# A change to a kernel

A Trainium2 kernel in Tile for eight cores. Each change is traced through the code before it is run; then its result is given, and at the end why.

## The inputs

From the reference program:

~~~python
kernel_name = 'mk_conv_preact_d4_conv_nchw256_r4_dbd8c4'
~~~

The reference program's inputs, by name, type and shape, before any split over the cores:

~~~text
x: bfloat16 [8, 64, 56, 56]
L0_conv_w1: bfloat16 [12, 64]
L0_conv_b1: bfloat16 [12]
L0_conv_w2: bfloat16 [576, 12]
L0_conv_b2: bfloat16 [576]
L0_conv_ws: bfloat16 [9, 64]
L0_conv_bs: bfloat16 [9]
L0_conv_fn_std: bfloat16 [576]
L1_conv_Wq: bfloat16 [8, 64]
L1_conv_bq: bfloat16 [8]
L1_conv_Wk: bfloat16 [8, 64]
L1_conv_bk: bfloat16 [8]
L1_conv_Wv: bfloat16 [64, 64]
L1_conv_bv: bfloat16 [64]
L2_conv_weight: bfloat16 [64, 64, 3, 3]
L2_conv_bias: bfloat16 [64]
L3_conv_q_w: bfloat16 [16, 64]
L3_conv_k_w: bfloat16 [16, 64]
L3_conv_v_w: bfloat16 [64, 64]
~~~

## The kernel

This version passes the check below.

~~~python
from contextlib import ExitStack
from concourse import bass, mybir
BF = mybir.dt.bfloat16
F32 = mybir.dt.float32
ALU = mybir.AluOpType
ACT = mybir.ActivationFunctionType
AX = mybir.AxisListType
C = 64
HH = 56
NT = HH * HH
NH = NT // 2
CH = 4
CW = 7 * HH
def input_shard_spec():
    return {"x": (("core_a", "core_b", "hbm"), None, None, None)}
def kernel(tc, ins, outs):
    nc = tc.nc
    V, S, G, T, SY = nc.vector, nc.scalar, nc.gpsimd, nc.tensor, nc.sync
    out = outs[0]
    x = ins["x"]
    with ExitStack() as st:
        ET = mybir.EngineType
        st.enter_context(tc.manual_schedule(engines={ET.DVE, ET.PE, ET.Activation, ET.Pool, ET.SP}))
        cp = st.enter_context(tc.sbuf_pool(name="const", bufs=1))
        wk = st.enter_context(tc.sbuf_pool(name="work", bufs=1))
        ap_ = st.enter_context(tc.sbuf_pool(name="attn", bufs=3))
        pre = ExitStack()
        ep = pre.enter_context(tc.sbuf_pool(name="early", bufs=1))
        zp = pre.enter_context(tc.sbuf_pool(name="zp", bufs=4))
        pp = pre.enter_context(tc.psum_pool(name="pp", bufs=4))
        psum = {"f": lambda dt=F32, w=512: pp.tile([128, w], dt, name="pt", tag="pt")}
        psum["d"] = None
        def acc():
            return pp.tile([128, 512], F32, name="acc", tag="acc")
        def sm(dt=F32, w=512):
            return psum["f"](dt, w)
        def ct(shape, dt, name):
            return cp.tile(shape, dt, name=name)
        xr = ep.tile([128, 57, HH], BF, name="xr")
        xf = x.rearrange("b c h w -> (b c) h w")
        SY.dma_start(out=xr[0:64, 1:29, :], in_=xf[:, 0:28, :])
        S.dma_start(out=xr[64:128, 0:28, :], in_=xf[:, 0:28, :])
        SY.dma_start(out=xr[0:64, 29:57, :], in_=xf[:, 28:56, :])
        S.dma_start(out=xr[64:128, 28:56, :], in_=xf[:, 28:56, :])
        ones128 = ct([128, 128], BF, "ones128")
        V.memset(ones128[:], 1.0)
        ident = ct([128, 128], BF, "ident")
        G.affine_select(out=ident[:], in_=ones128[:], pattern=[[-1, 128]], compare_op=ALU.is_equal,
                        fill=0.0, base=0, channel_multiplier=1)
        junk = ct([1, 4], F32, "junk")
        S.activation(out=junk[:, 0:1], in_=ones128[0:1, 0:1], func=ACT.Sqrt)
        ws_n = ct([9, C], BF, "ws_n")
        bs_n = ct([9, 1], BF, "bs_n")
        w1_n = ct([12, 2, C], BF, "w1_n")
        w2_n = ct([C, 9, 12], BF, "w2_n")
        b1_t = ct([12, 1], BF, "b1_t")
        b2_t = ct([128, 9], BF, "b2_t")
        fn_t = ct([128, 9], BF, "fn_t")
        G.dma_start(out=ws_n[:], in_=ins["L0_conv_ws"][:, :])
        G.dma_start(out=bs_n[:], in_=ins["L0_conv_bs"].rearrange("(k o) -> k o", o=1))
        S.dma_start(out=w2_n[:], in_=ins["L0_conv_w2"].rearrange("(c k) m -> c k m", k=9))
        SY.dma_start(out=w1_n[:], in_=ins["L0_conv_w1"][:, :].unsqueeze(1).broadcast_to([12, 2, C]))
        SY.dma_start(out=b1_t[:], in_=ins["L0_conv_b1"].rearrange("(k o) -> k o", o=1))
        for nm, t in (("L0_conv_b2", b2_t), ("L0_conv_fn_std", fn_t)):
            src = ins[nm].rearrange("(c k) -> c k", k=9)
            G.dma_start(out=t[0:64, :], in_=src)
            G.dma_start(out=t[64:128, :], in_=src)
        wc_n = ct([C, C, 9], BF, "wc_n")
        S.dma_start(out=wc_n[:], in_=ins["L2_conv_weight"].rearrange("o i u v -> o i (u v)"))
        wq1_n = ct([8, 2, C], BF, "wq1_n")
        wk1_n = ct([8, 2, C], BF, "wk1_n")
        bq1_t = ct([8, 1], BF, "bq1_t")
        bk1_t = ct([8, 1], BF, "bk1_t")
        wv1_n = ct([C, 2, C], BF, "wv1_n")
        bv1_t = ct([128, 1], BF, "bv1_t")
        b2c_t = ct([128, 1], BF, "b2c_t")
        wq_n = ct([16, 2, C], BF, "wq_n")
        wk_n = ct([16, 2, C], BF, "wk_n")
        wv_n = ct([C, 2, C], BF, "wv_n")
        SY.dma_start(out=wk1_n[:], in_=ins["L1_conv_Wk"][:, :].unsqueeze(1).broadcast_to([8, 2, C]))
        SY.dma_start(out=bq1_t[:], in_=ins["L1_conv_bq"].rearrange("(k o) -> k o", o=1))
        SY.dma_start(out=wv1_n[:], in_=ins["L1_conv_Wv"][:, :].unsqueeze(1).broadcast_to([C, 2, C]))
        SY.dma_start(out=wq1_n[:], in_=ins["L1_conv_Wq"][:, :].unsqueeze(1).broadcast_to([8, 2, C]))
        SY.dma_start(out=bk1_t[:], in_=ins["L1_conv_bk"].rearrange("(k o) -> k o", o=1))
        for h in range(2):
            SY.dma_start(out=bv1_t[64 * h:64 * h + 64, :], in_=ins["L1_conv_bv"].rearrange("(k o) -> k o", o=1))
            SY.dma_start(out=b2c_t[64 * h:64 * h + 64, :], in_=ins["L2_conv_bias"].rearrange("(k o) -> k o", o=1))
        SY.dma_start(out=wq_n[:], in_=ins["L3_conv_q_w"][:, :].unsqueeze(1).broadcast_to([16, 2, C]))
        SY.dma_start(out=wk_n[:], in_=ins["L3_conv_k_w"][:, :].unsqueeze(1).broadcast_to([16, 2, C]))
        SY.dma_start(out=wv_n[:], in_=ins["L3_conv_v_w"][:, :].unsqueeze(1).broadcast_to([C, 2, C]))
        V.memset(xr[0:64, 0:1, :], 0.0)
        V.memset(xr[64:128, 56:57, :], 0.0)
        bmask = ct([128, 128], BF, "bmask")
        V.memset(bmask[:], 0.0)
        V.memset(bmask[0:64, 0:64], 1.0)
        V.memset(bmask[64:128, 64:128], 1.0)
        ones1 = ct([1, 128], F32, "ones1")
        V.memset(ones1[:], 1.0)
        nhalf = ct([128, 1], F32, "nhalf")
        V.memset(nhalf[:], -0.5)
        er = ct([1, 2], F32, "er")
        V.memset(er[:, 0:1], 0.0)
        V.memset(er[:, 1:2], 1e-5)
        wst2 = ct([128, 2, 9], BF, "wst2")
        V.memset(wst2[:], 0.0)
        swid = ct([128, 128], BF, "swid")
        V.tensor_copy(out=swid[:, 0:64], in_=ident[:, 64:128])
        V.tensor_copy(out=swid[:, 64:128], in_=ident[:, 0:64])
        gm = ct([128, 128], F32, "gm")
        tA = ct([128, 128], BF, "tA")
        V.tensor_tensor(out=tA[:], in0=ident[:], in1=swid[:], op=ALU.add)
        tAv = tA[:].rearrange("p (n t) -> p n t", t=2)
        gmv = gm[:].rearrange("p (n t) -> p n t", t=2)
        V.tensor_tensor(out=tAv[:, :, 0], in0=tAv[:, :, 0], in1=tAv[:, :, 1], op=ALU.add)
        V.tensor_scalar(out=gmv, in0=tAv[:, :, 0].unsqueeze(2).broadcast_to([128, 64, 2]), scalar1=0.25,
                        scalar2=None, op0=ALU.mult)
        cm = ct([9, 9], F32, "cm")
        V.tensor_scalar(out=cm[:], in0=ident[0:9, 0:9], scalar1=-1.0 / 9.0, scalar2=None, op0=ALU.add)
        ones512 = ct([128, 512], BF, "ones512")
        G.memset(ones512[:], 1.0)
        def fill(n):
            if n:
                p = sm() if psum["d"] is None else psum["d"]
                for _ in range(n):
                    T.matmul(out=p[:], lhsT=ones128[:], rhs=ones512[:], start=True, stop=True)
        ws_f = ct([9, 2, C], F32, "ws_f")
        V.tensor_copy(out=ws_f[:], in_=ws_n[:].unsqueeze(1).broadcast_to([9, 2, C]))
        bs_f = ct([9, 1], F32, "bs_f")
        V.tensor_copy(out=bs_f[:], in_=bs_n[:])
        pw = sm()
        T.matmul(out=pw[:, 0:9], lhsT=ws_f[:].rearrange("k t c -> k (t c)"), rhs=cm[:], start=True, stop=True)
        T.matmul(out=pw[0:1, 16:25], lhsT=bs_f[:], rhs=cm[:], start=True, stop=True)
        for h in range(2):
            r = slice(64 * h, 64 * h + 64)
            V.tensor_copy(out=wst2[r, h, :], in_=pw[r, 0:9])
        bsr = ct([1, 26, 9], BF, "bsr")
        bsr2 = ct([1, 26, 9], BF, "bsr2")
        bsc = ct([1, 9], F32, "bsc")
        V.tensor_copy(out=bsc[:], in_=pw[0:1, 16:25])
        V.tensor_copy(out=bsr[:], in_=bsc[:].unsqueeze(1).broadcast_to([1, 26, 9]))
        V.tensor_tensor(out=bsr2[:], in0=bsc[:].unsqueeze(1).broadcast_to([1, 26, 9]), in1=bsr[:], op=ALU.subtract)
        tp = ep.tile([128, 57, HH + 2], BF, name="tp")
        t0 = ep.tile([128, 57, HH], BF, name="t0")
        G.memset(tp[:, :, 0:1], 0.0)
        G.memset(tp[:, :, HH + 1:HH + 2], 0.0)
        EK = ct([128, 9, 2, C], BF, "EK")
        G.memset(EK[:], 0.0)
        snc = ep.tile([128, NH], BF, name="snc")
        G.memset(snc[:], 0.0)
        G.tensor_copy(out=EK[0:18], in_=ident[0:18, 0:18].rearrange("p (h k) -> p k h", h=2).unsqueeze(3)
                      .broadcast_to([18, 9, 2, C]))
        p1 = sm(BF, 1024)
        T.transpose(out=p1[:, 0:12], in_=w1_n[:].rearrange("k t c -> k (t c)"), identity=ident[0:12, 0:12])
        w1T = ct([128, 12], BF, "w1T")
        S.activation(out=w1T[:], in_=p1[:, 0:12], func=ACT.Copy, scale=0.5)
        w2T = ct([12, 9, 2, C], BF, "w2T")
        p2 = sm(BF, 1024)
        for k in range(9):
            T.transpose(out=p2[0:12, 64 * k:64 * k + 64], in_=w2_n[:, k, :], identity=ident[0:64, 0:64])
        for h in range(2):
            S.activation(out=w2T[:, :, h, :], in_=p2[0:12, 0:576].rearrange("m (k c) -> m k c", k=9), func=ACT.Copy)
        def gn_stats(stats, tag, fills, mid=None):
            fill(fills[0])
            pg = sm()
            T.matmul(out=pg[:, 0:2], lhsT=ones1[:], rhs=er[:], start=True, stop=False)
            mv = wk.tile([128, 2], F32, name="mv" + tag)
            V.bn_aggr(out=mv[:], in_=stats[:].rearrange("p a b -> p (a b)"))
            V.scalar_tensor_tensor(out=mv[:, 1:2], in0=mv[:, 0:1], scalar=mv[:, 0:1], in1=mv[:, 1:2],
                                   op0=ALU.mult, op1=ALU.add)
            T.matmul(out=pg[:, 0:2], lhsT=gm[:], rhs=mv[:], start=False, stop=True)
            fill(fills[1])
            g2 = wk.tile([128, 2], F32, name="g2" + tag)
            V.tensor_copy(out=g2[:], in_=pg[:, 0:2])
            var = wk.tile([128, 1], F32, name="var" + tag)
            V.scalar_tensor_tensor(out=var[:], in0=g2[:, 0:1], scalar=g2[:, 0:1], in1=g2[:, 1:2],
                                   op0=ALU.mult, op1=ALU.subtract, reverse1=True)
            V.tensor_scalar(out=var[:], in0=var[:], scalar1=1e-5, scalar2=None, op0=ALU.max)
            a = wk.tile([128, 1], F32, name="a" + tag)
            G.tensor_tensor(out=a[:], in0=var[:], in1=nhalf[:], op=ALU.pow)
            if mid is not None:
                mid()
            return g2[:, 0:1], a, mv
        def norm(eng, dst, src, m, a, r=slice(0, 128)):
            eng.tensor_scalar(out=dst, in0=src, scalar1=m[r], scalar2=a[r, 0:1], op0=ALU.subtract, op1=ALU.mult)
        def mean_norm(m, a, mv, tag):
            mn = wk.tile([128, 1], BF, name="mn" + tag)
            V.tensor_scalar(out=mn[:], in0=mv[:, 0:1], scalar1=m, scalar2=a[:, 0:1], op0=ALU.subtract, op1=ALU.mult)
            return mn
        wct = wc_n[:].rearrange("o i k -> o k i")
        wneg = ct([C, 9, C], BF, "wneg")
        wtern = ct([C, 9, 2, C], BF, "wtern")
        def tern_a():
            V.tensor_scalar(out=wneg[:], in0=wct, scalar1=-0.05, scalar2=-1.0, op0=ALU.is_lt, op1=ALU.mult)
        def tern_b():
            V.scalar_tensor_tensor(out=wtern[:, :, 0, :], in0=wct, scalar=0.05, in1=wneg[:], op0=ALU.is_gt, op1=ALU.add)
        xa = xr[:, 1:57:2, :]
        st0 = wk.tile([128, CH, 6], F32, name="st0")
        for ch in range(CH):
            V.bn_stats(out=st0[:, ch, :], in_=xa[:, 7 * ch:7 * ch + 7, :])
        m0, a0, mv0 = gn_stats(st0, "0", (4, 5), tern_a)
        b0 = wk.tile([128, 1], F32, name="b0")
        V.scalar_tensor_tensor(out=b0[:], in0=m0, scalar=-1.0, in1=a0[:], op0=ALU.mult, op1=ALU.mult)
        x0a = ep.tile([128, 28, HH], BF, name="x0a")
        norm(V, x0a[:], xa, m0, a0)
        x0f = x0a[:].rearrange("p a b -> p (a b)")
        mn0 = mean_norm(m0, a0, mv0, "0")
        S.activation(out=tp[:, 0:29, 1:HH + 1], in_=xr[:, 0:29, :], func=ACT.Identity, scale=a0[:, 0:1], bias=b0[:, 0:1])
        G.tensor_scalar(out=t0[:], in0=xr[:], scalar1=a0[:, 0:1], scalar2=b0[:, 0:1], op0=ALU.mult, op1=ALU.add)
        pst = acc()
        T.matmul(out=pst[:, 0:234], lhsT=ones128[0:1, :], rhs=bsr[:].rearrange("p t k -> p (t k)"), start=True, stop=False)
        for t in range(13):
            n = min(128, NH - 128 * t)
            T.matmul(out=pst[0:n, 18 * t:18 * t + 18], lhsT=x0f[:, 128 * t:128 * t + n],
                     rhs=wst2[:].rearrange("p h k -> p (h k)"), start=False, stop=False)
        T.matmul(out=pst[:, 0:234], lhsT=ones128[0:1, :], rhs=bsr2[:].rearrange("p t k -> p (t k)"), start=False, stop=True)
        pm = acc()
        T.matmul(out=pm[0:12, 0:1], lhsT=w1T[:], rhs=mn0[:], start=True, stop=True)
        norm(V, tp[:, 29:57, 1:HH + 1], xr[:, 29:57, :], m0, a0)
        g0 = float(2.0 ** 0.5 / 3.0)
        sT = ep.tile([128, 26, 9], F32, name="sT")
        S.activation(out=sT[:], in_=pst[:, 0:234].rearrange("p (t k) -> p t k", k=9), func=ACT.Square)
        y1 = wk.tile([12, 1], BF, name="y1")
        V.tensor_scalar(out=y1[:], in0=pm[0:12, 0:1], scalar1=b1_t[:, 0:1], scalar2=0.0, op0=ALU.add, op1=ALU.max)
        fill(3)
        py = acc()
        for k in range(9):
            T.matmul(out=py[:, k:k + 1], lhsT=w2T[:, k].rearrange("m t c -> m (t c)"), rhs=y1[:], start=True, stop=True)
        ssq = wk.tile([128, 26], F32, name="ssq")
        V.tensor_reduce(out=ssq[:], in_=sT[:], axis=AX.X, op=ALU.add)
        S.activation(out=ssq[:], in_=ssq[:], func=ACT.Sqrt, scale=0.125 / (g0 * g0))
        y2 = wk.tile([128, 9], F32, name="y2")
        V.tensor_tensor(out=y2[:], in0=py[:, 0:9], in1=b2_t[:], op=ALU.add)
        yst = wk.tile([128, 6], F32, name="yst")
        V.bn_stats(out=yst[:], in_=y2[:])
        V.tensor_scalar(out=ssq[:], in0=ssq[:], scalar1=1e-10 / g0, scalar2=None, op0=ALU.add)
        V.reciprocal(out=ssq[:], in_=ssq[:])
        sn = ep.tile([128, 13, 18], BF, name="sn")
        V.tensor_tensor(out=sn[:].rearrange("p t (h k) -> p (t h) k", h=2),
                        in0=pst[:, 0:234].rearrange("p (t k) -> p t k", k=9),
                        in1=ssq[:].unsqueeze(2).broadcast_to([128, 26, 9]), op=ALU.mult)
        ymv = wk.tile([128, 2], F32, name="ymv")
        V.bn_aggr(out=ymv[:], in_=yst[:])
        ysd = wk.tile([128, 1], F32, name="ysd")
        V.tensor_scalar(out=ysd[:], in0=ymv[:, 1:2], scalar1=9.0 / 8.0, scalar2=0.0, op0=ALU.mult, op1=ALU.max)
        S.activation(out=ysd[:], in_=ysd[:], func=ACT.Sqrt)
        fill(7)
        prs = []
        for q in range(4):
            n0, n1 = 4 * q, min(13, 4 * q + 4)
            pr = sm()
            prs.append(pr)
            for t in range(n0, n1):
                n = min(128, NH - 128 * t)
                T.matmul(out=pr[0:18, 128 * (t - n0):128 * (t - n0) + n], lhsT=sn[0:n, t, :],
                         rhs=ident[0:n, 0:n], start=True, stop=True)
            w = min(NH, 512 * (q + 1)) - 512 * q
            if q % 2 == 0:
                S.activation(out=snc[0:18, 512 * q:512 * q + w], in_=pr[0:18, 0:w], func=ACT.Copy)
            else:
                V.tensor_copy(out=snc[0:18, 512 * q:512 * q + w], in_=pr[0:18, 0:w])
        G.memset(t0[0:64, 0:1, :], 0.0)
        G.memset(t0[64:128, 56:57, :], 0.0)
        G.memset(tp[0:64, 0:1, :], 0.0)
        G.memset(tp[64:128, 56:57, :], 0.0)
        DT = [1, 4, 7, 6]
        AT = [0, 2, 3, 5, 8]
        sbc = ep.tile([128, 4, NH], BF, name="sbc")
        zd = ep.tile([128, 4, 28, HH], BF, name="zd")
        for i, k in enumerate(DT):
            for h in range(2):
                SY.dma_start(out=sbc[64 * h:64 * h + 64, i, :],
                             in_=snc[9 * h + k:9 * h + k + 1, :].unsqueeze(1).broadcast_to([1, 64, NH]))
        V.tensor_scalar(out=ysd[:], in0=ysd[:], scalar1=1e-10, scalar2=None, op0=ALU.add)
        V.reciprocal(out=ysd[:], in_=ysd[:])
        V.tensor_scalar(out=y2[:], in0=y2[:], scalar1=ymv[:, 0:1], scalar2=ysd[:, 0:1], op0=ALU.subtract, op1=ALU.mult)
        cf = wk.tile([128, 9], BF, name="cf")
        V.tensor_tensor(out=cf[:], in0=y2[:], in1=fn_t[:], op=ALU.mult)
        DG = ep.tile([128, 9, 128], BF, name="DG")
        V.tensor_tensor(out=DG[:], in0=swid[:].unsqueeze(1).broadcast_to([128, 9, 128]),
                        in1=cf[:].unsqueeze(2).broadcast_to([128, 9, 128]), op=ALU.mult)
        def tapsrc(k, j0, nj):
            dy, dx = divmod(k, 3)
            r0 = 2 * j0 + dy
            if dx == 1:
                return t0[:, r0:r0 + 2 * nj - 1:2, :]
            return tp[:, r0:r0 + 2 * nj - 1:2, dx:dx + HH]
        x1 = wk.tile([128, 28, HH], BF, name="x1")
        st1 = wk.tile([128, CH, 6], F32, name="st1")
        x1f = x1[:].rearrange("p a b -> p (a b)")
        po1 = []
        for ch in range(CH):
            po = acc()
            po1.append(po)
            T.matmul(out=po[:, 0:CW], lhsT=swid[:], rhs=xa[:, 7 * ch:7 * ch + 7, :], start=True, stop=False)
        zz = {}
        def bcast(ch):
            for i, k in enumerate(AT):
                pb = sm()
                T.matmul(out=pb[:, 0:CW], lhsT=EK[:, k].rearrange("p h c -> p (h c)"), rhs=snc[:, CW * ch:CW * ch + CW],
                         start=True, stop=True)
                s_ = zp.tile([128, 7, HH], BF, name="ssb", tag="ssb", bufs=8)
                S.activation(out=s_[:], in_=pb[:, 0:CW].rearrange("p (a b) -> p a b", a=7), func=ACT.Copy)
                z = zp.tile([128, 7, HH], BF, name="z", tag="z", bufs=20)
                eng = G if i < 2 else V
                eng.tensor_tensor(out=z[:], in0=s_[:], in1=tapsrc(k, 7 * ch, 7), op=ALU.mult)
                zz[ch, i] = z
        def accum(ch):
            for i in (2, 3, 4, 0, 1):
                T.matmul(out=po1[ch][:, 0:CW], lhsT=DG[:, AT[i], :], rhs=zz[ch, i][:], start=False, stop=False)
        def dtap(i):
            V.tensor_tensor(out=zd[:, i], in0=sbc[:, i].rearrange("p (a b) -> p a b", b=HH), in1=tapsrc(DT[i], 0, 28),
                            op=ALU.mult)
        def daccum(i):
            for ch in range(CH):
                T.matmul(out=po1[ch][:, 0:CW], lhsT=DG[:, DT[i], :], rhs=zd[:, i, 7 * ch:7 * ch + 7, :],
                         start=False, stop=False)
        def fin(ch):
            V.tensor_tensor(out=zd[:, 3, 7 * ch:7 * ch + 7, :],
                            in0=sbc[:, 3, CW * ch:CW * ch + CW].rearrange("p (a b) -> p a b", b=HH),
                            in1=tapsrc(DT[3], 7 * ch, 7), op=ALU.mult)
            T.matmul(out=po1[ch][:, 0:CW], lhsT=DG[:, DT[3], :], rhs=zd[:, 3, 7 * ch:7 * ch + 7, :],
                     start=False, stop=True)
        def stat(ch):
            V.bn_stats(out=st1[:, ch, :], in_=po1[ch][:, 0:CW])
            S.activation(out=x1f[:, CW * ch:CW * ch + CW], in_=po1[ch][:, 0:CW], func=ACT.Copy)
        bcast(0)
        dtap(0)
        bcast(1)
        accum(0)
        daccum(0)
        dtap(1)
        bcast(2)
        accum(1)
        daccum(1)
        dtap(2)
        bcast(3)
        accum(2)
        daccum(2)
        fin(0)
        fin(1)
        fin(2)
        stat(0)
        stat(1)
        accum(3)
        fin(3)
        stat(2)
        stat(3)
        wk1T = ct([128, 8], BF, "wk1T")
        bqb = ct([8, 128], BF, "bqb")
        WV1 = ct([128, 128], BF, "WV1")
        bv1f = ct([128, 1], F32, "bv1f")
        b2cf = ct([128, 1], F32, "b2cf")
        G.memset(WV1[:], 0.0)
        G.tensor_scalar(out=bqb[:], in0=ones128[0:8, :], scalar1=bq1_t[:, 0:1], scalar2=None, op0=ALU.mult)
        G.tensor_copy(out=bv1f[:], in_=bv1_t[:])
        G.tensor_copy(out=b2cf[:], in_=b2c_t[:])
        p3 = sm(BF, 1024)
        T.transpose(out=p3[:, 0:8], in_=wk1_n[:].rearrange("k t c -> k (t c)"), identity=ident[0:8, 0:8])
        T.transpose(out=p3[:, 64:128], in_=wv1_n[:].rearrange("k t c -> k (t c)"), identity=ident[0:64, 0:64])
        S.activation(out=wk1T[:], in_=p3[:, 0:8], func=ACT.Copy, scale=0.5)
        for h in range(2):
            r = slice(64 * h, 64 * h + 64)
            S.activation(out=WV1[r, r], in_=p3[r, 64:128], func=ACT.Copy)
        S.activation(out=junk[:, 1:2], in_=x1f[0:1, NH - 1:NH], func=ACT.Sigmoid)
        m1, a1, mv1 = gn_stats(st1, "1", (3, 8), tern_b)
        xn1 = ep.tile([128, NH], BF, name="xn1")
        norm(V, xn1[:, 0:CW], x1f[:, 0:CW], m1, a1)
        mn1 = mean_norm(m1, a1, mv1, "1")
        norm(V, xn1[:, CW:2 * CW], x1f[:, CW:2 * CW], m1, a1)
        norm(V, xn1[:, 2 * CW:], x1f[:, 2 * CW:], m1, a1)
        vv = []
        for ch in range(CH):
            sl = slice(CW * ch, CW * ch + CW)
            pb = sm()
            T.matmul(out=pb[:, 0:CW], lhsT=WV1[:], rhs=xn1[:, sl], start=True, stop=True)
            v1 = zp.tile([128, CW], BF, name="v1", tag="v1")
            S.activation(out=v1[:], in_=pb[:, 0:CW], func=ACT.Identity, bias=bv1f[:, 0:1])
            vv.append(v1)
        pk = acc()
        T.matmul(out=pk[0:8, 0:1], lhsT=wk1T[:], rhs=mn1[:], start=True, stop=True)
        km = wk.tile([8, 1], BF, name="km")
        V.tensor_tensor(out=km[:], in0=pk[0:8, 0:1], in1=bk1_t[:], op=ALU.add)
        pu = acc()
        T.matmul(out=pu[:, 0:1], lhsT=wq1_n[:].rearrange("k t c -> k (t c)"), rhs=km[:], start=True, stop=True)
        T.matmul(out=pu[:, 1:2], lhsT=bqb[:], rhs=km[:], start=True, stop=True)
        ud = wk.tile([128, 2], F32, name="ud")
        V.tensor_copy(out=ud[:], in_=pu[:, 0:2])
        WU = wk.tile([128, 128], BF, name="WU")
        V.tensor_scalar(out=WU[:], in0=bmask[:], scalar1=ud[:, 0:1], scalar2=None, op0=ALU.mult)
        WC = ct([128, 2, 3, 128], BF, "WC")
        G.tensor_copy(out=wtern[:, :, 1, :], in_=wtern[:, :, 0, :])
        G.memset(WC[:], 0.0)
        xs = ep.tile([128, 29, HH + 2], BF, name="xs")
        G.memset(xs[:, :, 0:1], 0.0)
        G.memset(xs[:, :, HH + 1:HH + 2], 0.0)
        G.memset(xs[0:64, 0:1, :], 0.0)
        G.memset(xs[64:128, 28:29, :], 0.0)
        def tern_t():
            for u in range(3):
                p = sm(BF, 1024)
                for v in range(3):
                    T.transpose(out=p[:, 64 * v:64 * v + 64], in_=wtern[:, 3 * u + v].rearrange("o t i -> o (t i)"),
                                identity=ident[0:64, 0:64])
                pv = p[:, 0:192].rearrange("i (v o) -> i v o", v=3)
                lo = [(0, 64), (1, 0), (1, 64)][u]
                hi = [(0, 0), (0, 64), (1, 0)][u]
                S.activation(out=WC[0:64, lo[0], :, lo[1]:lo[1] + 64], in_=pv[0:64], func=ACT.Copy)
                S.activation(out=WC[64:128, hi[0], :, hi[1]:hi[1] + 64], in_=pv[64:128], func=ACT.Copy)
        x2 = wk.tile([128, NH], BF, name="x2")
        st2 = wk.tile([128, CH, 6], F32, name="st2")
        for ch in range(CH):
            sl = slice(CW * ch, CW * ch + CW)
            pb = sm()
            T.matmul(out=pb[:, 0:CW], lhsT=WU[:], rhs=xn1[:, sl], start=True, stop=True)
            at = zp.tile([128, CW], BF, name="at", tag="at")
            S.activation(out=at[:], in_=pb[:, 0:CW], func=ACT.Sigmoid, bias=ud[:, 1:2])
            tm = zp.tile([128, CW], BF, name="tm", tag="tm")
            V.tensor_tensor(out=tm[:], in0=vv[ch][:], in1=at[:], op=ALU.mult)
            V.tensor_tensor(out=x2[:, sl], in0=tm[:], in1=x1f[:, sl], op=ALU.add)
            V.bn_stats(out=st2[:, ch, :], in_=x2[:, sl])
        tern_t()
        S.activation(out=junk[:, 2:3], in_=at[0:1, 0:1], func=ACT.Exp)
        m2, a2, _ = gn_stats(st2, "2", (8, 8))
        x2r = x2[:].rearrange("p (a b) -> p a b", b=HH)
        j0 = 0
        for j1 in (8, 15, 22, 28):
            norm(V, xs[0:64, 1 + j0:1 + j1, 1:HH + 1], x2r[0:64, j0:j1], m2, a2, slice(0, 64))
            norm(V, xs[64:128, j0:j1, 1:HH + 1], x2r[64:128, j0:j1], m2, a2, slice(64, 128))
            j0 = j1
        WQ = ct([128, 2, 4, 32], BF, "WQ")
        WK = ct([128, 2, 4, 32], BF, "WK")
        WV = ct([128, 2, C], BF, "WV")
        G.memset(WQ[:], 0.0)
        G.memset(WK[:], 0.0)
        G.memset(WV[:], 0.0)
        VA = wk.tile([128, 26, 128], BF, name="VA")
        Kr = wk.tile([128, 2, 128], BF, name="Kr")
        p4 = sm(BF, 1024)
        for i, n in enumerate((wq_n, wk_n)):
            T.transpose(out=p4[:, 16 * i:16 * i + 16], in_=n[:].rearrange("k t c -> k (t c)"), identity=ident[0:16, 0:16])
        T.transpose(out=p4[:, 64:128], in_=wv_n[:].rearrange("k t c -> k (t c)"), identity=ident[0:64, 0:64])
        for h in range(2):
            r = slice(64 * h, 64 * h + 64)
            for i, W in enumerate((WQ, WK)):
                S.activation(out=W[r, h, :, 0:16], in_=p4[r, 16 * i:16 * i + 16].unsqueeze(1).broadcast_to([64, 4, 16]),
                             func=ACT.Copy)
            S.activation(out=WV[r, h, :], in_=p4[r, 64:128], func=ACT.Copy)
        G.memset(VA[:, 0:24, 64:128], 1.0)
        G.memset(VA[:, 24:26, :], 0.0)
        G.memset(VA[0:64, 24, 64:128], 1.0)
        G.memset(VA[64:128, 25, 64:128], 1.0)
        G.memset(Kr[:], 0.0)
        x3 = wk.tile([128, NH], BF, name="x3")
        st3 = wk.tile([128, CH, 6], F32, name="st3")
        for ch in range(CH):
            sl = slice(CW * ch, CW * ch + CW)
            pb = sm()
            for ab in range(2):
                for v in range(3):
                    T.matmul(out=pb[:, 0:CW], lhsT=WC[:, ab, v, :], rhs=xs[:, 7 * ch + ab:7 * ch + ab + 7, v:v + HH],
                             start=(ab == 0 and v == 0), stop=(ab == 1 and v == 2))
            V.scalar_tensor_tensor(out=x3[:, sl], in0=pb[:, 0:CW], scalar=b2cf[:, 0:1], in1=x2[:, sl],
                                   op0=ALU.add, op1=ALU.add)
            V.bn_stats(out=st3[:, ch, :], in_=x3[:, sl])
        m3, a3, _ = gn_stats(st3, "3", (5, 9))
        xn3 = wk.tile([128, NH], BF, name="xn3")
        for ch in range(CH):
            norm(V, xn3[:, CW * ch:CW * ch + CW], x3[:, CW * ch:CW * ch + CW], m3, a3)
        Qt = wk.tile([128, 28, 2, HH], BF, name="Qt")
        Kt = wk.tile([128, 2, NH], BF, name="Kt")
        def proj_q(pq, ch, h, eng):
            sl = slice(CW * ch, CW * ch + CW)
            T.matmul(out=pq[:, 0:CW], lhsT=WQ[:, h].rearrange("p g k -> p (g k)"), rhs=xn3[:, sl], start=True, stop=True)
            src = pq[:, 0:CW].rearrange("p (a b) -> p a b", b=HH)
            dst = Qt[:, 7 * ch:7 * ch + 7, 1 - h, :]
            if eng is S:
                S.activation(out=dst, in_=src, func=ACT.Copy)
            else:
                V.tensor_copy(out=dst, in_=src)
        def proj_k(pq, ch, h, eng):
            sl = slice(CW * ch, CW * ch + CW)
            T.matmul(out=pq[:, 0:CW], lhsT=WK[:, h].rearrange("p g k -> p (g k)"), rhs=xn3[:, sl], start=True, stop=True)
            if eng is S:
                S.activation(out=Kt[:, h, sl], in_=pq[:, 0:CW], func=ACT.Copy)
            else:
                V.tensor_copy(out=Kt[:, h, sl], in_=pq[:, 0:CW])
            if ch == 3:
                for j in range(2):
                    V.tensor_copy(out=Kr[:, j, 64 * j + 32 * h:64 * j + 32 * h + 32], in_=pq[:, CW - 32:CW])
        def proj_v(pv, q):
            for t in range(4 * q, 4 * q + 4):
                T.matmul(out=pv[:, 128 * (t - 4 * q):128 * (t - 4 * q) + 128], lhsT=xn3[:, 128 * t:128 * t + 128],
                         rhs=WV[:].rearrange("p h c -> p (h c)"), start=True, stop=True)
            V.tensor_copy(out=VA[:, 8 * q:8 * q + 8, 0:64], in_=pv[:].rearrange("p (t c) -> p t c", c=64))
        def proj_vr(pv):
            for j in range(4):
                T.matmul(out=pv[32 * j:32 * j + 32, 0:64], lhsT=xn3[:, 1536:1568], rhs=WV[:, j % 2, :], start=True, stop=True)
            for j in range(2):
                r = slice(64 * j, 64 * j + 64)
                V.tensor_copy(out=VA[r, 24 + j, 0:64], in_=pv[r, 0:64])
        for h in range(2):
            proj_q(sm(), 0, h, V)
            proj_k(sm(), 0, h, S)
        for h in range(2):
            proj_k(acc(), 1, h, V)
        proj_v(acc(), 0)
        pre.close()
        lp = st.enter_context(tc.sbuf_pool(name="late", bufs=1))
        ps = st.enter_context(tc.psum_pool(name="ps", bufs=2, reuse_waits="tile"))
        psum["f"] = lambda dt=F32, w=512: ps.tile([128, w], dt, name="sm", tag="sm")
        def big():
            return ps.tile([128, 3, 512], F32, name="big", tag="big")
        Qf = Qt[:].rearrange("p a t b -> p (a t b)")
        x3i = wk.tile([64, 28, 2, HH], BF, name="x3i")
        x3if = x3i[:].rearrange("p a t b -> p (a t b)")
        qb = [(512 * i, 512) for i in range(5)] + [(2560, 256), (2816, 256), (3072, 64)]
        osb, every = [], []
        for i, (q0, n) in enumerate(qb):
            osb.append(wk.tile([64, n], BF, name=f"osb{i}"))
            every.append(lp.tile([64, 8, n], BF, name=f"ev{i}"))
        def klhs(t, g):
            return Kt[32 * g:32 * g + 32, t % 2, 128 * (t // 2):128 * (t // 2) + 128]
        def tile_unit(b, ts):
            q0, n = qb[b]
            return ([(t, q0, n, n * i) for i, t in enumerate(ts)], [(b, t, n * i, n) for i, t in enumerate(ts)])
        units = []
        for b in (0, 2):
            units += [tile_unit(b, [t]) for t in range(24)]
            units += [([(-1, qb[b][0], 512, 0)], [(b, 24, 0, 512), (b + 1, 25, 0, 512)])]
            units += [tile_unit(b + 1, [t]) for t in range(24)]
        units += [tile_unit(4, [t]) for t in range(24)]
        units += [([(-1, qb[4][0], 512, 0)], [(4, 24, 0, 512), (5, 25, 0, 256), (-6, 25, 256, 256)])]
        for b in (5, 6):
            units += [tile_unit(b, [t, t + 1]) for t in range(0, 24, 2)]
        last = [tile_unit(7, list(range(8 * i, 8 * i + 8))) for i in range(3)]
        groups = [units[g:g + 3] for g in range(0, len(units), 3)] + [last, "rest"]
        po, held = {}, {}
        done = {i: 0 for i in range(len(qb))}
        incs = {}
        def finish(i, p):
            q0, n = qb[i]
            rc = ap_.tile([64, 512], F32, name="rc", tag="rc", bufs=2)
            if i == 0:
                pc = ap_.tile([128, 512], F32, name="pc", tag="pc", bufs=1)
                V.tensor_copy(out=pc[:, 0:n], in_=p)
                p = pc
            V.reciprocal(out=rc[:, 0:n], in_=p[64:128, 0:n])
            V.tensor_tensor(out=rc[:, 0:n], in0=p[0:64, 0:n], in1=rc[:, 0:n], op=ALU.mult)
            V.tensor_tensor(out=osb[i][:], in0=rc[:, 0:n], in1=x3if[:, q0:q0 + n], op=ALU.add)
        def av(b, t, rhs):
            if b < 0:
                held[-b] = (t, rhs)
                return
            if b in held:
                t_, rhs_ = held.pop(b)
                av(b, t_, rhs_)
            if b not in po:
                po[b] = sm()[:, 0:qb[b][1]]
            T.matmul(out=po[b], lhsT=VA[:, t, :], rhs=rhs, start=(done[b] == 0), stop=(done[b] == 24))
            done[b] += 1
            if done[b] == 25:
                finish(b, po[b])
                send(b)
        def s_group(grp):
            pb = big()
            A = ap_.tile([128, 3, 512], BF, name="A", tag="A", bufs=8)
            if grp == "rest":
                q0 = qb[7][0]
                T.matmul(out=pb[:, 0, 0:64], lhsT=Kr[0:32, 0], rhs=Qf[0:32, q0:q0 + 64], start=True, stop=True)
                S.activation(out=A[:, 0, 0:64], in_=pb[:, 0, 0:64], func=ACT.Exp)
                return A
            for j, (sp, _) in enumerate(grp):
                r = slice(32 * j, 32 * j + 32)
                for t, q0, n, c0 in sp:
                    if t >= 0:
                        T.matmul(out=pb[:, j, c0:c0 + n], lhsT=klhs(t, j), rhs=Qf[r, q0:q0 + n], start=True, stop=True)
                    else:
                        for d in range(2):
                            T.matmul(out=pb[:, j, :], lhsT=Kr[r, d], rhs=Qf[r, q0 + 512 * d:q0 + 512 * d + 512],
                                     start=(d == 0), stop=(d == 1))
            S.activation(out=A[:], in_=pb[:], func=ACT.Exp)
            return A
        def av_group(grp, A):
            if grp == "rest":
                av(7, 24, A[:, 0, 0:64])
                return
            for j, (_, apieces) in enumerate(grp):
                for b, t, c0, n in apieces:
                    av(b, t, A[:, j, c0:c0 + n])
        of = out.rearrange("b c h w -> c b (h w)")
        LAG = 2
        As = {}
        nextav = [0]
        def step(g):
            As[g] = s_group(groups[g])
        def avs(upto):
            while nextav[0] <= upto:
                g = nextav[0]
                av_group(groups[g], As.pop(g))
                nextav[0] += 1
        pj = [sm()]
        psum["d"] = pj[0]
        def send(i):
            pend.append(i)
        def real_send(i):
            incs[i] = cc.remote_dma_broadcast_einops(every[i][:], osb[i][:], remote_sem=cc.sems[i],
                                                     repeat="R p f -> S p R f")
        pend = []
        G.tensor_copy(out=x3i[:, :, 1, :], in_=x3[0:64].rearrange("p (a b) -> p a b", b=HH))
        G.tensor_copy(out=x3i[:, :, 0, :], in_=x3[64:128].rearrange("p (a b) -> p a b", b=HH))
        with tc.collective(replica_groups=[list(range(8))], shared_outs=[e[:] for e in every], sems=len(qb)) as cc:
            send = real_send
            P = pj[0]
            side = {0: [lambda: proj_k(P, 2, 0, V)], 1: [lambda: proj_k(P, 2, 1, V), lambda: fill(1)], 2: [lambda: proj_v(P, 1)],
                    3: [lambda: proj_k(P, 3, 0, V)], 4: [lambda: proj_k(P, 3, 1, V)], 5: [lambda: proj_v(P, 2)],
                    6: [lambda: proj_vr(P)], 7: [lambda: proj_q(P, 1, 1, V)], 9: [lambda: proj_q(P, 2, 0, V)],
                    10: [lambda: proj_q(P, 2, 1, V)], 11: [lambda: proj_q(P, 3, 0, V)], 12: [lambda: proj_q(P, 3, 1, V)]}
            for g in range(len(groups)):
                step(g)
                for f in side.get(g, []):
                    f()
                if g >= LAG:
                    avs(g - LAG)
                if g == 6:
                    proj_q(P, 1, 0, V)
            avs(len(groups) - 1)
            for i in range(len(qb)):
                cc.wait_inc(cc.sems[i], incs[i], acquire=[every[i][:]])
                SY.dma_start(out=of[:, :, qb[i][0]:qb[i][0] + qb[i][1]], in_=every[i][:])
~~~

## The check

Each version is built for the chip and then run in the instruction-level simulator with its race detector on. The run must end, and the outputs must be finite and agree with the reference within bounds. A version can fail by a data race, a semaphore race, a deadlock, NaN or inf, wrong values, a read of memory that it has not written, or a refusal by the build. The simulator fills memory that was never written with NaN and refuses most reads of bytes that still belong to an earlier tile. Tile gives a tile its slot at its first write; tiles of one tag take their slots in the order in which the code first writes them, while other ready work may be reordered; a deadlock over slots is found when the kernel is built.

## Change 1, to the kernel above

~~~diff
--- before.py
+++ after.py
@@ -433,6 +433,12 @@
         G.memset(WQ[:], 0.0)
         G.memset(WK[:], 0.0)
         G.memset(WV[:], 0.0)
+        WN = ct([128, 2, 2, 16], BF, "WN")
+        G.memset(WN[:], 0.0)
+        identf = ct([128, 128], F32, "identf")
+        G.tensor_copy(out=identf[:], in_=ident[:])
+        qk2 = wk.tile([128, 2, 26], F32, name="qk2")
+        G.memset(qk2[:], 0.0)
         VA = wk.tile([128, 26, 128], BF, name="VA")
         Kr = wk.tile([128, 2, 128], BF, name="Kr")
         p4 = sm(BF, 1024)
@@ -445,6 +451,7 @@
                 S.activation(out=W[r, h, :, 0:16], in_=p4[r, 16 * i:16 * i + 16].unsqueeze(1).broadcast_to([64, 4, 16]),
                              func=ACT.Copy)
             S.activation(out=WV[r, h, :], in_=p4[r, 64:128], func=ACT.Copy)
+            S.activation(out=WN[r, h], in_=p4[r, 0:32].rearrange("p (a k) -> p a k", a=2), func=ACT.Copy)
         G.memset(VA[:, 0:24, 64:128], 1.0)
         G.memset(VA[:, 24:26, :], 0.0)
         G.memset(VA[0:64, 24, 64:128], 1.0)
@@ -547,7 +554,9 @@
             V.reciprocal(out=rc[:, 0:n], in_=p[64:128, 0:n])
             V.tensor_tensor(out=rc[:, 0:n], in0=p[0:64, 0:n], in1=rc[:, 0:n], op=ALU.mult)
             V.tensor_tensor(out=osb[i][:], in0=rc[:, 0:n], in1=x3if[:, q0:q0 + n], op=ALU.add)
-        def av(b, t, rhs):
+        held_fin = []
+        pbt, At = {}, {}
+        def av(b, t, rhs, redo=False):
             if b < 0:
                 held[-b] = (t, rhs)
                 return
@@ -558,12 +567,16 @@
                 po[b] = sm()[:, 0:qb[b][1]]
             T.matmul(out=po[b], lhsT=VA[:, t, :], rhs=rhs, start=(done[b] == 0), stop=(done[b] == 24))
             done[b] += 1
-            if done[b] == 25:
-                finish(b, po[b])
-                send(b)
-        def s_group(grp):
-            pb = big()
-            A = ap_.tile([128, 3, 512], BF, name="A", tag="A", bufs=8)
+            if done[b] == 25 and not redo:
+                if held_fin is not None:
+                    held_fin.append(b)
+                else:
+                    finish(b, po[b])
+                    send(b)
+        def s_group(grp, pb=None, A=None):
+            if pb is None:
+                pb = big()
+                A = ap_.tile([128, 3, 512], BF, name="A", tag="A", bufs=8)
             if grp == "rest":
                 q0 = qb[7][0]
                 T.matmul(out=pb[:, 0, 0:64], lhsT=Kr[0:32, 0], rhs=Qf[0:32, q0:q0 + 64], start=True, stop=True)
@@ -580,49 +593,133 @@
                                      start=(d == 0), stop=(d == 1))
             S.activation(out=A[:], in_=pb[:], func=ACT.Exp)
             return A
-        def av_group(grp, A):
+        def av_group(grp, A, redo=False):
             if grp == "rest":
-                av(7, 24, A[:, 0, 0:64])
+                av(7, 24, A[:, 0, 0:64], redo)
                 return
             for j, (_, apieces) in enumerate(grp):
                 for b, t, c0, n in apieces:
-                    av(b, t, A[:, j, c0:c0 + n])
+                    av(b, t, A[:, j, c0:c0 + n], redo)
         of = out.rearrange("b c h w -> c b (h w)")
         LAG = 2
         As = {}
         nextav = [0]
         def step(g):
-            As[g] = s_group(groups[g])
+            pbt[g] = big()
+            At[g] = ap_.tile([128, 3, 512], BF, name="A", tag="A", bufs=8)
+            As[g] = s_group(groups[g], pbt[g], At[g])
+            if g > 10:
+                pbt.clear()
+                At.clear()
         def avs(upto):
             while nextav[0] <= upto:
                 g = nextav[0]
                 av_group(groups[g], As.pop(g))
                 nextav[0] += 1
-        pj = [sm()]
-        psum["d"] = pj[0]
-        def send(i):
-            pend.append(i)
-        def real_send(i):
-            incs[i] = cc.remote_dma_broadcast_einops(every[i][:], osb[i][:], remote_sem=cc.sems[i],
-                                                     repeat="R p f -> S p R f")
-        pend = []
+        P = sm()
+        psum["d"] = P
         G.tensor_copy(out=x3i[:, :, 1, :], in_=x3[0:64].rearrange("p (a b) -> p a b", b=HH))
         G.tensor_copy(out=x3i[:, :, 0, :], in_=x3[64:128].rearrange("p (a b) -> p a b", b=HH))
+        def norms(t0_, t1_):
+            nt = t1_ - t0_
+            for t in range(t0_, t1_):
+                n = min(128, NH - 128 * t)
+                T.matmul(out=P[0:n, 64 * (t - t0_):64 * (t - t0_) + 64], lhsT=xn3[:, 128 * t:128 * t + n],
+                         rhs=WN[:].rearrange("p h a k -> p (h a k)"), start=True, stop=True)
+            for n, a, b in ((128, t0_, min(t1_, 12)), (32, 12, t1_)):
+                if b <= a:
+                    continue
+                w = 64 * (b - a)
+                c0 = 64 * (a - t0_)
+                sq = ap_.tile([128, 512], BF, name="sq", tag="sq", bufs=1)
+                V.tensor_copy(out=sq[0:n, 0:w], in_=P[0:n, c0:c0 + w])
+                V.tensor_tensor(out=sq[0:n, 0:w], in0=sq[0:n, 0:w], in1=sq[0:n, 0:w], op=ALU.mult)
+                V.tensor_reduce(out=qk2[0:n, :, 2 * a:2 * b].rearrange("p a (t h) -> p t h a", h=2),
+                                in_=sq[0:n, 0:w].rearrange("p (t h a k) -> p t h a k", h=2, a=2, k=16), axis=AX.X, op=ALU.add)
+        flag = wk.tile([1, 1], mybir.dt.int32, name="flag")
+        qkm = wk.tile([128, 2], F32, name="qkm")
+        qk1 = wk.tile([1, 3], F32, name="qk1")
+        def bound():
+            V.tensor_reduce(out=qkm[:], in_=qk2[:], axis=AX.X, op=ALU.max)
+            for a in range(2):
+                T.matmul(out=P[0:1, 128 * a:128 * a + 128], lhsT=qkm[:, a:a + 1], rhs=identf[:], start=True, stop=True)
+            V.tensor_reduce(out=qk1[:, 0:2], in_=P[0:1, 0:256].rearrange("p (a q) -> p a q", a=2), axis=AX.X, op=ALU.max)
+            V.tensor_tensor(out=qk1[:, 2:3], in0=qk1[:, 0:1], in1=qk1[:, 1:2], op=ALU.mult)
+            V.tensor_scalar(out=flag[:], in0=qk1[:, 2:3], scalar1=70.0 * 70.0, scalar2=None, op0=ALU.is_gt)
+        side = {0: [lambda: proj_k(P, 2, 0, V)], 1: [lambda: proj_k(P, 2, 1, V), lambda: fill(1)], 2: [lambda: proj_v(P, 1)],
+                3: [lambda: proj_k(P, 3, 0, V)], 4: [lambda: proj_k(P, 3, 1, V)], 5: [lambda: proj_v(P, 2)],
+                6: [lambda: proj_q(P, 1, 0, V)], 7: [lambda: norms(0, 8)], 8: [lambda: proj_q(P, 2, 1, V)],
+                9: [lambda: proj_q(P, 3, 1, V)]}
+        late = {5: [lambda: proj_vr(P)], 6: [lambda: proj_q(P, 1, 1, V)], 7: [lambda: norms(8, 13), lambda: proj_q(P, 2, 0, V)],
+                8: [lambda: proj_q(P, 3, 0, V)], 9: [lambda: bound()]}
+        NG = 10
+        for g in range(NG):
+            step(g)
+            for f in side.get(g, []):
+                f()
+            if g >= LAG:
+                avs(g - LAG)
+            for f in late.get(g, []):
+                f()
+        avs(NG - 2)
+        rv = nc.values_load(flag[0:1, 0:1], min_val=0, max_val=1)
+        with tc.If(rv > 0):
+            pbs = [pbt[NG - 2], pbt[NG - 1]]
+            As_ = [At[NG - 2], At[NG - 1]]
+            Kf = Kt[:].rearrange("p h n -> p (h n)")
+            mx = wk.tile([128, 25, 3], F32, name="mx")
+            V.memset(mx[:], 0.0)
+            for t in range(25):
+                n = min(128, NT - 128 * t)
+                for u in range(3):
+                    pb = pbs[(3 * t + u) % 2]
+                    cs = range(3 * u, min(7, 3 * u + 3))
+                    for c_ in cs:
+                        T.matmul(out=pb[0:n, c_ - 3 * u, 0:448], lhsT=Qf[0:32, 128 * t:128 * t + n],
+                                 rhs=Kf[0:32, 448 * c_:448 * c_ + 448], start=True, stop=True)
+                    V.tensor_reduce(out=mx[0:n, t, u:u + 1], in_=pb[0:n, 0:len(cs), 0:448], axis=AX.XY, op=ALU.max)
+            nm = wk.tile([128, 25], F32, name="nm")
+            V.tensor_reduce(out=nm[:], in_=mx[:], axis=AX.X, op=ALU.max)
+            V.tensor_scalar(out=nm[:], in0=nm[:], scalar1=-1.0, scalar2=None, op0=ALU.mult)
+            nh = wk.tile([128, 2, 25], BF, name="nh")
+            V.tensor_copy(out=nh[:, 0], in_=nm[:])
+            V.tensor_tensor(out=nh[:, 1], in0=nm[:], in1=nh[:, 0], op=ALU.subtract)
+            Lm = wk.tile([128, 128], BF, name="Lm")
+            V.memset(Lm[:], 0.0)
+            for t in range(25):
+                n = min(128, NT - 128 * t)
+                for i in range(2):
+                    V.tensor_copy(out=Lm[:, 16 + i:128:32], in_=nh[:, i, t:t + 1].broadcast_to([128, 4]))
+                T.matmul(out=P[:, 0:n], lhsT=Lm[0:n, :], rhs=ident[0:n, 0:n], start=True, stop=True)
+                V.tensor_tensor(out=Qf[:, 128 * t:128 * t + n], in0=Qf[:, 128 * t:128 * t + n], in1=P[:, 0:n], op=ALU.add)
+            ind = wk.tile([128, 3], F32, name="ind")
+            for i in range(2):
+                V.tensor_reduce(out=ind[:, i:i + 1], in_=ident[:, 16 + i:128:32], axis=AX.X, op=ALU.add)
+            V.tensor_tensor(out=ind[:, 2:3], in0=ind[:, 0:1], in1=ind[:, 1:2], op=ALU.add)
+            V.tensor_scalar(out=Kf, in0=Kf, scalar1=ind[:, 2:3], scalar2=None, op0=ALU.add)
+            for j in range(2):
+                kr = Kr[:, j, 64 * j:64 * j + 64]
+                V.tensor_scalar(out=kr, in0=kr, scalar1=ind[:, 2:3], scalar2=None, op0=ALU.add)
+            keep = dict(done)
+            for b in (0, 1):
+                done[b] = 0
+            for g in range(NG):
+                A = As_[1] if g == NG - 1 else As_[0]
+                s_group(groups[g], pbs[g % 2], A)
+                if g < NG - 1:
+                    av_group(groups[g], A, redo=True)
+            assert done == keep
         with tc.collective(replica_groups=[list(range(8))], shared_outs=[e[:] for e in every], sems=len(qb)) as cc:
-            send = real_send
-            P = pj[0]
-            side = {0: [lambda: proj_k(P, 2, 0, V)], 1: [lambda: proj_k(P, 2, 1, V), lambda: fill(1)], 2: [lambda: proj_v(P, 1)],
-                    3: [lambda: proj_k(P, 3, 0, V)], 4: [lambda: proj_k(P, 3, 1, V)], 5: [lambda: proj_v(P, 2)],
-                    6: [lambda: proj_vr(P)], 7: [lambda: proj_q(P, 1, 1, V)], 9: [lambda: proj_q(P, 2, 0, V)],
-                    10: [lambda: proj_q(P, 2, 1, V)], 11: [lambda: proj_q(P, 3, 0, V)], 12: [lambda: proj_q(P, 3, 1, V)]}
-            for g in range(len(groups)):
+            def send(i):
+                incs[i] = cc.remote_dma_broadcast_einops(every[i][:], osb[i][:], remote_sem=cc.sems[i],
+                                                         repeat="R p f -> S p R f")
+            for b in held_fin:
+                finish(b, po[b])
+                send(b)
+            held_fin = None
+            for g in range(NG, len(groups)):
                 step(g)
-                for f in side.get(g, []):
-                    f()
-                if g >= LAG:
-                    avs(g - LAG)
-                if g == 6:
-                    proj_q(P, 1, 0, V)
+                avs(g - LAG)
             avs(len(groups) - 1)
             for i in range(len(qb)):
                 cc.wait_inc(cc.sems[i], incs[i], acquire=[every[i][:]])
~~~

### Trace

1. Hunks in order.
 - Setup: new SBUF tiles `WN`, `identf`, `qk2`, with memsets and a copy on GpSimd.
 - Weight loop: `WN[r, h]` is filled from `p4[r, 0:32]`.
 - `av`: a `redo` argument. With `held_fin` a list, a finished block is appended there instead of going to `finish` and `send`.
 - `s_group`: takes `pb` and `A` from the caller. `av_group` passes `redo` on.
 - `step`: keeps the `big` and `A` tiles in `pbt` and `At`.
 - `pj` becomes `P = sm()`, a tile of tag "sm" in pool `ps`. `norms` and `bound` use P.
 - Schedule: groups 0 to 9 run before the collective, then `avs(NG - 2)`, then `values_load`, then a `tc.If` body using `pbs`, `As_`, P, and `po` through `av_group(..., redo=True)`.
 - Collective: the held blocks are finished first, then groups 10 onward run.

2. `WN`. Columns 0:16 and 16:32 of p4 hold the transposed q and k weights, both written by `T.transpose` in the loop over `(wq_n, wk_n)`. Both partition halves are valid because the natural weights are broadcast twice. The remaining half of `WN` is zero from `G.memset(WN[:], 0.0)`. Every byte has a writer before `norms` reads it.

3. `norms(0, 8)`: eight matmuls of 64 columns fill P[:, 0:512], exactly one bank. The tuple loop gives (128, 0, 8), w=512. The second entry has a=12, b=8 and is skipped. `norms(8, 13)`: t=8..11 fill columns 0:256 on 128 partitions, and t=12 fills columns 256:320 on 32 rows. The loop gives (128, 8, 12), w=256, c0=0, then (32, 12, 13), w=64, c0=256. Reads match writes. `qk2` gets columns 2a:2b of 26, and the rows missing for t=12 are zero from the memset. The reduce output is F32, so there is no low-precision sum. The input view has dims p, t, h, a, k, but t, h and a are contiguous and can merge. Whether the builder merges them is not printed.

4. `bound`: the two matmuls have F32 operands with K=128, M=1 and N=128, into P[0:1, 0:256]. VectorE reads one PSUM tensor input at a time. `flag` is an int32 SBUF tile. These are legal operands.

5. Does moving the projections leave any read early? Group 8 holds units 24, 25 and 26. Units 25 and 26 read Qf columns 512:1024. Chunk 0 covers columns 0:784 and chunk 1 covers 784:1568. Chunk 1 is written by side 6 and late 6, before step 8. Keys: group 6 has t=18..20, so t//2 reaches 10 and keys reach 1408, chunk 3, written at sides 3 and 4. Kr is written there too. `VA[:, 24]` and `VA[:, 25]` come from late 5, before avs(8). No hole appears here.

6. PSUM slots. Pool `ps` has `bufs=2`. Tag "big" is 3 banks × 2 = 6 banks, and tag "sm" is 1 bank × 2 = 2 banks. The total is 8 banks, which is all of PSUM as the Trainium skill's PSUM page gives it. So exactly two "sm" tiles may be live at once.

7. Which "sm" tiles are created in the new program? First `P = sm()`, first written at g=0 by `proj_k(P, 2, 0, V)`. Second, `po[0] = sm()`, first written at g=2 in avs(0). Third, `po[1]`, created at the first `av(1, ...)`.

8. When is `po[1]` first written? The units for b=0 are 24 tile units, then `([(-1, ...)], [(0, 24, 0, 512), (1, 25, 0, 512)])`, then 24 units for block 1. Unit 24 is j=0 of group 8 (units 24, 25, 26). The call `avs(NG - 2)` is `avs(8)`, so group 8 is done before `values_load`. There `av(0, 24, ...)` takes done[0] to 25, then `av(1, 25, ...)` runs `po[b] = sm()[:, 0:qb[b][1]]` and a matmul into it. The third "sm" tile is therefore first written before the If.

9. Is one of the two slots free at that point? In the code before the change, done[0]=25 called `finish(0, po[0])` at once, whose copy to `pc` was the last read of `po[0]`. Its slot was thus free for `po[1]` while P was still used up to g=12. Now `if held_fin is not None: held_fin.append(b)` holds, because `held_fin = []`. `finish(0, po[0])` runs only in `for b in held_fin:` inside the collective, after the If. In addition the redo writes `po[0]` again inside the If: done[0] is set to 0 and group 0 calls `av(0, 0, ...)`.

10. Could P have been released by then? Its last use before the If is `bound()` at late 9, ahead of avs(8). However the If body holds `T.matmul(out=P[:, 0:n], lhsT=Lm[0:n, :], rhs=ident[0:n, 0:n], start=True, stop=True)` and a VectorE add reading P. Those accesses are traced whatever the flag is at run time. Tile's release of a tile depends on all its accessors, so P is released only after the If.

11. The cycle is therefore: the first write of `po[1]` needs a slot of tag "sm". Slot one belongs to P until the If body has been issued, and slot two to `po[0]` until `finish(0, ...)` after the If. Can the If go ahead of that first write? The If body itself writes `po[1]` in the redo (group 8 with `redo=True` calls `av(1, 25, ...)`), and that write follows the first one in program order on the same tile. TensorE work under this manual schedule also keeps code order for one tag. The If cannot be hoisted, so neither slot is ever returned. The wait closes on itself for every input, whether or not the flag is set.

12. Other pools. "big": tiles 8 and 9 are the two live ones, used in the If. Step 10 asks for a third only after the If, so this closes. "A": 8 buffers; tiles 8 and 9 are kept, and the next ones come after the If. `rc` and `pc` are unchanged in count. Python scope: `held_fin = None` is set in the enclosing function and `av` reads the closure, so later blocks go to `send`. Counts: before the redo, done[0]=25 and done[1]=3 from unit 24 and two units of group 8. The redo of groups 0..8 gives the same, so the assert holds.

13. If body operands: `mx` is F32 and zeroed. Reads of pb cover `0:len(cs)` and `0:448`, which were just written. `nh` and `Lm` are bf16 SBUF tiles, and `Qf` plus P is one PSUM input. Nothing here would be refused by a stated rule. New SBUF growth is a few KiB at most, so space is no concern.

14. Weighing: the slot wait of step 11 holds on every schedule, and is found when the kernel is built. A refusal of an operand, such as the five-dim reduce view of step 3 or an unseen rule of `values_load`, is only possible and rests on unseen lines. The forecast is a deadlock over the two "sm" slots with P, `po[0]` and `po[1]` all live across the If.

Verdict before the run: it deadlocks (chance of passing: 5 in 100).

### Result

The version deadlocked.

~~~text
concourse.bass_interp.DeadlockException: Deadlock detected!
Tile sm_1053 (needed by I-1054, InstMatmult from kernel.py::568) is waiting for a slot of tag 'sm' (without tag= or offset=, a tile's tag is its name) of pool 'ps' (bufs=2); all of that tag's slots are held by sm_888, sm_922.
If the tiles on a line above must be live at the same time, raise bufs= for their tag or give some of them another tag.
Core 0, ins I-1055, InstMatmult from kernel.py::568 deadlocked waiting for instruction I-1054, InstMatmult from kernel.py::568 to start in instruction I-1055
Core 0, ins I-1056, InstMatmult from kernel.py::568 deadlocked waiting for instruction I-1055, InstMatmult from kernel.py::568 to start in instruction I-1056
Core 0, ins I-1060, InstTensorLoad from kernel.py::665 deadlocked waiting for instruction I-1056, InstMatmult from kernel.py::568 to start in instruction I-1060
Core 0, ins I-1071, BassTileConditionalBlock from kernel.py::666 deadlocked waiting for instruction I-1054, InstMatmult from kernel.py::568 to complete in instruction I-1071
Core 0, ins I-1071, BassTileConditionalBlock from kernel.py::666 deadlocked waiting for instruction I-1055, InstMatmult from kernel.py::568 to complete in instruction I-1071
Core 0, ins I-1071, BassTileConditionalBlock from kernel.py::666 deadlocked waiting for instruction I-1060, InstTensorLoad from kernel.py::665 to start in instruction I-1071
Core 0, ins I-1509, InstRemoteDMABroadcastHostgenTriggerAnt from kernel.py::712 deadlocked waiting for instruction I-1071, BassTileConditionalBlock from kernel.py::666 to start in instruction I-1509
Core 0, ins I-1510, InstRegisterAlu from kernel.py::712 deadlocked waiting for instruction I-1509, InstRemoteDMABroadcastHostgenTriggerAnt from kernel.py::712 to start in instruction I-1510
Core 0, ins I-1513, InstTensorCopy fro
~~~

## Trying a fix

Step 11 found it: `sm_1053` is likely `po[1]`, wanted by I-1054 in `av`; `sm_888` and `sm_922` are likely P and `po[0]`. The If, I-1071, waits for I-1054. Group 8 must be multiplied only after the If, and the redo must stop at group 7.

~~~diff
--- before.py
+++ after.py
@@ -662,5 +662,4 @@
             for f in late.get(g, []):
                 f()
-        avs(NG - 2)
         rv = nc.values_load(flag[0:1, 0:1], min_val=0, max_val=1)
         with tc.If(rv > 0):
@@ -707,5 +706,5 @@
                 A = As_[1] if g == NG - 1 else As_[0]
                 s_group(groups[g], pbs[g % 2], A)
-                if g < NG - 1:
+                if g < NG - LAG:
                     av_group(groups[g], A, redo=True)
             assert done == keep
~~~

Before the If only P and `po[0]` exist, with `done[0]` at 24; the redo of groups 0 to 7 restores that count. Groups 8 and 9 keep their own A tiles. After the If P is released, `avs(8)` finishes block 0 inside the collective, and `po[1]` has a slot. The open accumulation of `po[0]` crosses the If. The main risk is a build rule for the If body or the reduce views that the deadlock hid. Chance of passing: 77 in 100.

The patched version passed the check.

The pass confirms that the build finds slots and that the values agree; the patched version was not run on a chip. No message shows whether the flag was set, so the pass need not have run the body of the If. The patch cures the fault: no third "sm" tile is written before the If ends. It gives up group 8's products before the If and leaves `held_fin` empty. "Group 8 must be multiplied only after the If" is too strong: a live "big" tile in place of P inside the block would also free a slot.

## Why change 1 failed

By the check's statement a tile takes its slot at its first write, and the message adds that the tag has only `bufs` slots, two for "sm" in pool `ps`. Before the change no conditional block stood between these tiles: `finish` ran as soon as a block reached 25, so `po[0]` gave its slot to `po[1]` while P kept the other until its last projection.

On a chip. The build stops while the instructions are being ordered, so no program exists and nothing reaches a chip.

The trace in hindsight. Steps 8 to 11 decided it, and they hold: the first write of `po[1]` inside `avs(8)`, `po[0]` held by the deferred `finish`, and P held by its use in the `If`.

Step 11's clause on TensorE order under this manual schedule leaned on the check's rule for tiles of one tag; the message bears it out, since I-1055 waits for I-1054 to start and the conditional block waits for both to complete. Step 3 left open whether the five-dim view builds; the patched version keeps those lines and passed, so that doubt closes, as does step 14's about `values_load`. No second fault showed.

To carry over. When, under a manual schedule of all engines as here, a change defers the last read of a pool tile past a conditional block, or uses an older tile inside the block, count the tiles of that tag first written before the block and still needed in it or after it: these alone must not exceed `bufs`.
